# A change to a kernel

A Trainium2 kernel in raw Bass. Each change is traced through the code before it is run; then its result is given, and at the end why.

## The inputs

From the reference program:

~~~python
kernel_name = 'mk_adj_ffn_d2_adj_r2_a0d0bd'
~~~

The reference program's inputs, by name, type and shape:

~~~text
x: float32 [5000, 128]
adj: float32 [5000, 5000]
L0_gnn_h0: float32 [5000, 128]
L0_gnn_y: float32 [5000, 16]
L0_ffn_Wr: float32 [128, 8]
L0_ffn_W1s: float32 [128, 512]
L0_ffn_b1s: float32 [512]
L0_ffn_W2s: float32 [512, 128]
L0_ffn_b2s: float32 [128]
L0_ffn_W1p: float32 [8, 128, 512]
L0_ffn_b1p: float32 [8, 512]
L0_ffn_W2p: float32 [8, 512, 128]
L0_ffn_b2p: float32 [8, 128]
L1_gnn_weight: float32 [257, 128]
L1_gnn_bias: float32 [128]
L1_ffn_gate_w: float32 [128, 8]
L1_ffn_gate_b: float32 [8]
L1_ffn_W1: float32 [8, 128, 256]
L1_ffn_b1: float32 [8, 256]
L1_ffn_W2: float32 [8, 256, 128]
L1_ffn_b2: float32 [8, 128]
~~~

## The kernel

This version passes the check below. Parts that the changes do not touch are left out, as marked.

~~~python
from contextlib import ExitStack
import numpy as np
import concourse.bass as bass
from concourse import mybir
ALU = mybir.AluOpType
ACT = mybir.ActivationFunctionType
F32 = mybir.dt.float32
F32R = mybir.dt.float32r
BF16 = mybir.dt.bfloat16
U32 = mybir.dt.uint32
AX = mybir.AxisListType
N = 5000
P = 128
D = 128
CW = 512
CH = -(-N // CW)
NB = CH * CW // P
TB = CW // P
CLS = 16
E = 8
ALPHA = 0.1
L1_EPS = 1e-12
LN_EPS = 1e-5
LB = 4
LOADS = NB // LB
LAG = 2
STEPS = NB + LAG + 1
M_BUFS = 4
ADJ_BUFS = 5
H_BUFS = 3
ABS_BUFS = 8
GROUPS = P // 32
HID = (4, 2)
TILE = CW
REGION = CH * CW
TILES = (2 * CH * CW + E * (TILE - 1)) // TILE
SLOTS = E * REGION + TILE
LAST_ROW = E * REGION
ROW = D + 2
IDC, WTC = D, D + 1
XT_BUFS, WB_BUFS, YO_BUFS, YIN_BUFS = 4, 3, 2, 4
NO_ROW = 1e9
FAR = 1e30
REST_OF = tuple(E * (hid + 1) + 1 for hid in HID)
REST = sum(REST_OF)
BLOB = tuple(4 * D * hid - D * hid + D + hid for hid in HID)
def pairs_of(k):
    if k < 2:
        return list(range(k + 1))
    n = CH - 2
    half = [n // 2] if k - 2 < n // 2 else []
    return sorted([0, 1, k] + [(k - 2 + d) % n + 2 for d in list(range(1, n // 2)) + half])
PAIRS = [pairs_of(k) for k in range(CH)]
def load_order():
    loads, held, number = [], {}, {}
    for k in range(CH):
        for i in range(LOADS):
            for out in (False, True):
                l = i
                if out and k == 0:
# ... lines 61 to 72 left out
LOAD_ORDER = load_order()
SLOT_LOADS = [sum(ld[3] == slot for ld in LOAD_ORDER) for slot in range(5)]
LOAD_AT = {(k, l, out): (slot, 16 * n) for k, l, out, slot, n, _ in LOAD_ORDER}
A_AT = {"aggregate": 0, "residual": 9, "stats": 10, "var": 11, "power": 12, "norm": 13, "turn": 16, "copy": 17,
        "router": 19, "logits": 20, "top": (21, 22, 23), "weights": 26, "rank": 25, "place": 27, "scatter": 29,
        "high": 38, "low": 40, "up": (2, 11, 20, 29), "down": (4, 13, 22, 31), "add": 33}
Z_AT = {"bias": 1, "edge": 2, "aux": 3, "turn_aux": 7, "copy_aux": 9, "product": 10, "aggregate": 1, "residual": 11,
        "stats": 12, "var": 13, "power": 14, "norm": 16, "turn": 18, "copy": 19, "router": 20, "logits": 21,
        "top": (23, 25, 27), "exp": (23, 25, 27, 29), "weights": 33, "rank": 29, "place": 31, "scatter": 36}
def plain(k, b):
    return isinstance(k, int) and k == 0 or b % 4 == 3
SPLITS = NB - NB // 4
def split_at(b):
    return b // 4 * 3 + b % 4
def split_block(i):
    return i // 3 * 4 + i % 3
def width(k):
    return N - (CH - 1) * CW if isinstance(k, int) and k == CH - 1 else CW
def hidden_before(t):
    return HID[0] * min(t, TILES) + HID[1] * max(t - TILES, 0)
def kernel_body(nc, x_t, adj_in, adj_out, h0_t, y_t, wr0, w1s, b1_0, w2s, b2_0,
# ... lines 94 to 96 left out
    def sb(name, shape, dt=F32):
        t = ctx.enter_context(nc.sbuf_tensor(name, shape, dt))
        place[name] = nc.sbuf_base - int(np.prod(shape[1:])) * mybir.dt.size(dt)
        return t
    def over(name, shape, dt, old, offset=0):
        return nc.alloc_sbuf_tensor_at(name, shape, dt, offset=place[old] + offset)
    def psum(name):
        return ctx.enter_context(nc.psum_tensor(name, [P, CW], F32))
    def sem(name):
        return ctx.enter_context(nc.semaphore(name))
# ... lines 107 to 111 left out
    ring = sb("ring", [P, 5, LB * CW])
    ws1h = sb("ws1h", [P, HID[0] * P], F32R)
    ws1l = sb("ws1l", [P, HID[0] * P], F32R)
    ws2 = sb("ws2", [P, HID[0], D])
    wb = sb("wb", [P, WB_BUFS, BLOB[0]], F32R)
    xrow = sb("xrow", [P, TB, 2, ROW])
    xt = sb("xt", [P, XT_BUFS, TB, ROW])
    yo = sb("yo", [P, YO_BUFS, TB, D])
    m = sb("m", [P, M_BUFS, CW])
    h = sb("h", [P, H_BUFS, CW])
    mabs = sb("mabs", [P, ABS_BUFS, CW])
    aggf = sb("aggf", [P, CW])
    xnf = sb("xnf", [P, CW])
    xnfh = sb("xnfh", [P, CW], F32R)
    xnfl = sb("xnfl", [P, CW], F32R)
    ffn = sb("ffn", [P, CW])
    term = sb("term", [P, CW])
    aux = sb("aux", [P, TB, D])
    xnl = over("xnl", [P, CH * CW], F32R, "stage")
    hflat = h[:].rearrange("p b n -> p (b n)")
    whigh = over("whigh", [P, E * CW], F32R, "wb")
    wlow = over("wlow", [P, 4 * CW], F32R, "xt")
    xnh = ysta[:].rearrange("p (b d) -> p b d", b=NB)
    xnl_rows = xnl[:].rearrange("p (b d) -> p b d", b=NB)
    adj_over_wb = over("adj_over_wb", [P, 2, 4, CW], F32R, "wb")
    adj_over_m = over("adj_over_m", [P, 2, CW], F32R, "m", 2 * CW * 4)
    wgs = m[:, 0, 0:2 * D].rearrange("p (g o) -> p g o", g=2)
    wedge, wbias, auxf = m[:, 0, 2 * D:3 * D], m[:, 0, 3 * D:4 * D], m[:, 1, :]
    y_back = over("y_back", [P, YIN_BUFS, 2, CW], F32, "wb")
    y_last = ring[:].rearrange("p l n -> p (l n)").rearrange("p (j c n) -> p j c n", j=CH, c=2)
    absum = term
    passed = aggf[:, 0:TILES * E].rearrange("p (t e) -> p t e", e=E)
    shifted = aggf[:, CW - TILES * E:].rearrange("p (t e) -> p t e", e=E)
    over_limit = aggf[:, TILES * E:TILES * E + E * CH].rearrange("p (e c) -> p e c", e=E)
    stats0 = term[:, 0:NB * 6].rearrange("p (b s) -> p b s", b=NB)
    ident = sb("ident", [P, P])
    picks = sb("picks", [P, 64])
    groups = sb("groups", [P, 2])
    upper = sb("upper", [P, P], BF16)
    every = sb("every", [P, P], BF16)
    b1 = sb("b1", [P, (1 + E) * HID[0]])
# ... lines 153 to 202 left out
    def adj_part(low, b):
        i = split_at(b) % ADJ_BUFS
        return adj_over_wb[:, low, i, :] if i < 4 else adj_over_m[:, low, :]
    def xnl_chunk(c):
        return xnl[:, c * CW:(c + 1) * CW]
# ... lines 208 to 210 left out
    dbank = [psum("d0"), psum("d1")]
    misc = psum("misc")
    rows_dram = nc.dram_tensor("rows_scratch", [SLOTS, ROW], F32, kind="Internal").ap()
    blob_dram = [nc.dram_tensor(f"blob_scratch{i}", [E, P, BLOB[i]], F32, kind="Internal").ap() for i in range(2)]
    b2_dram = nc.dram_tensor("b2_scratch", [E, 2, D], F32, kind="Internal").ap()
    y_dram = [nc.dram_tensor(f"y_scratch{i}", [2 * P * NB, D], F32, kind="Internal").ap() for i in range(2)]
# ... lines 217 to 220 left out
    weights_landed = sem("weights_landed")
    up_landed, upz_landed = sem("up_landed"), sem("upz_landed")
    up_high, up_split = sem("up_high"), sem("up_split")
    b2_summed = sem("b2_summed")
    b2_turned, b2_copied, b2_written = sem("b2_turned"), sem("b2_copied"), sem("b2_written")
# ... lines 226 to 228 left out
    y_high, y_split = sem("y_high"), sem("y_split")
    ymov_landed = sem("ymov_landed")
    dve_carried, pool_carried, sp_carried = sem("dve_carried"), sem("pool_carried"), sem("sp_carried")
    setup_chain, setup_rstd = sem("setup_chain"), sem("setup_rstd")
    xn_ready = sem("xn_ready")
    ring_landed = [sem(f"ring_landed{i}") for i in range(7)]
    edges_read, redge_chain = sem("edges_read"), sem("redge_chain")
    cols_added, cols_made, groups_made = sem("cols_added"), sem("cols_made"), sem("groups_made")
    abs_copied = sem("abs_copied")
    graph_weights_landed, h0_landed = sem("graph_weights_landed"), sem("h0_landed")
    s_made, m_made, abs_made, abs_added = sem("s_made"), sem("m_made"), sem("abs_made"), sem("abs_added")
    rowsum_made, rl_chain = sem("rowsum_made"), sem("rl_chain")
    ffn_up, ffn_gelu, ffn_down, ffn_added = sem("ffn_up"), sem("ffn_gelu"), sem("ffn_down"), sem("ffn_added")
    xnf_high, xnf_split = sem("xnf_high"), sem("xnf_split")
    oh_made, rank_made, posn_read, idx_made = sem("oh_made"), sem("rank_made"), sem("posn_read"), sem("idx_made")
    top2_made, ex2_made, weights_made = sem("top2_made"), sem("ex2_made"), sem("weights_made")
    row_doubled, rows_scattered = sem("row_doubled"), sem("rows_scattered")
    rows_nulled = [sem(f"rows_nulled{i}") for i in range(3)]
    place_chain, table_chain, table_made = sem("place_chain"), sem("table_chain"), sem("table_made")
    xt_landed = [sem(f"xt_landed{i}") for i in range(XT_BUFS)]
    wb_landed = [sem(f"wb_landed{i}") for i in range(WB_BUFS)]
# ... lines 250 to 261 left out
    NAMES = ["agg_blocks", "aggf_made", "agg_turned", "mid_chain", "mid_var", "mid_rstd", "xnc_made", "xnc_turned",
             "xnf_made", "router_made", "lg_made", "router_chain", "exp_made", "top_chain", "weight_chain"]
    SA = {n: sem("a_" + n) for n in NAMES if n != "exp_made"}
    SZ = {n: sem("b_" + n) for n in NAMES}
    def wait(eng, s, value):
        if isinstance(value, int) and value <= 0:
            return
        eng.wait_ge(s, value)
    def carry(eng, s):
        eng.sem_inc(s, 1)
    def cols(chunk):
        return bass.ds(chunk * CW, CW)
    def blks(chunk):
        return bass.ds(chunk * TB, TB)
    def a_pipeline(eng, iteration):
        for k in range(CH):
            iteration(k, True, k >= 1, k >= 2)
        iteration(CH, False, True, True)
        iteration(CH + 1, False, False, True)
    def z_pipeline(eng, iteration):
        for k in range(3):
            iteration(k, True, k >= 1)
        with eng.Fori(3, CH - 1) as k:
            iteration(k, True, True)
        iteration(CH - 1, True, True)
        iteration(CH, False, True)
    def split_low(eng, low, raw, high):
        return eng.tensor_tensor(low, raw, high.bitcast(F32), ALU.subtract)
    YP = 2 * CW
    Y_PIECES = CH * CW // YP
    Y_BLOCKS = YP // P
    pick = [picks[:, 31 - c:63 - c] for c in range(2)]
    def slot_part(slot, b, n=CW):
        if slot < 5:
            return ring[:, slot, b * CW:b * CW + n]
        return stage[:, ((slot - 5) * LB + b) * CW:((slot - 5) * LB + b) * CW + n]
    def slot_whole(slot, n):
        whole = ring[:, slot, :] if slot < 5 else stage[:, (slot - 5) * LB * CW:(slot - 4) * LB * CW]
        return whole if n == CW else whole.rearrange("p (b c) -> p b c", c=CW)[:, :, 0:n]
    def adj_block(adj, k, l):
        n, whole = width(k), adj[k, :, l * LB * CW:(l + 1) * LB * CW]
        return whole if n == CW else whole.rearrange("p (b c) -> p b c", c=CW)[:, :, 0:n]
    def edges_done(k, l):
        return LB * (sum(len(PAIRS[c]) for c in range(k)) + PAIRS[k].index(l) + 1)
    def cols_done(k, l):
        return sum(c != i for c in range(k + 1) for i in PAIRS[c] if c < k or i <= l)
    def y_piece(c):
        raw = hflat[:, 0:YP] if c == 0 else stage[:, (c - 1) * YP:c * YP]
        return raw, slice(c * YP, (c + 1) * YP)
    def up_weights(i):
        if i == 0:
            return ffn[:], ws1h[:], ws1l[:]
        n = i - 1 if i <= E else i - 1 - E
        at, low = slice(n * CW, (n + 1) * CW), slice(n % 4 * CW, (n % 4 + 1) * CW)
        return stage[:, at], whigh[:, at], wlow[:, low]
    def z_landed(k, l):
        return 16 * (SLOT_LOADS[l % 5] + k * (LOADS // 5) + l // 5 + 1)
    def tile_layer(t):
        return 0 if t < TILES else 1
    def tile_part(t, what, hb=0):
        hid = HID[tile_layer(t)]
        at, n = {"high": (hb * D, D), "low": ((hid + hb) * D, D), "down": ((2 * hid + hb) * D, D),
                 "bias2": (3 * hid * D, D), "bias1": ((3 * hid + 1) * D + hb, 1)}[what]
        part = wb[:, t % WB_BUFS, at:at + n]
        return part if what in ("high", "low") else part.bitcast(F32)
    def tile_count(i, last):
        return len(range(i, last, YO_BUFS))
    def load_back(eng, dst, layer, j, landed):
        eng.dma_start(dst, y_dram[layer].rearrange("(c p b) d -> p c (b d)", c=2, p=P)[:, :, j * TB * D:(j + 1) * TB * D]
                      ).then_inc(landed, 16)
    block = ctx.enter_context(nc.Block())
    @block.sync
    def _(sp):
        def load_x(i):
            sp.dma_start(xres[:, i * 10:(i + 1) * 10, :], x_t[:, i * 10:(i + 1) * 10, :]).then_inc(x_landed[i], 16)
        def load_adj(k, l, out, slot, old):
            if old is not None:
                k0, l0, out0 = old
                if out0 and l0 != k0:
# ... lines 341 to 345 left out
            elif slot >= 5:
                sp.wait_ge(up_split, 1 + E + 4)
            sp.dma_start(slot_whole(slot, width(k)), adj_block(adj_out if out else adj_in, k, l)
                         ).then_inc(ring_landed[slot], 16)
        def load_next(count):
            for k, l, out, slot, n, old in LOAD_ORDER[load_next_at[0]:load_next_at[0] + count]:
                load_adj(k, l, out, slot, old)
            load_next_at[0] += count
        load_next_at = [0]
        def load_ymov(k, buf):
            wait(sp, s_made, (k - 1) * NB)
            wait(sp, ymov_landed, 64 * k)
            for dst, src in enumerate((0, 2, 1, 3)):
                sp.dma_start(ymov[32 * dst:32 * dst + 32, buf, :].bitcast(F32),
                             ysta[32 * src:32 * src + 32, cols(k)].bitcast(F32)
                             ).then_inc(ymov_landed, 16)
        def load_y(first, last, landed):
            n = (last - first) * YP
            dst = hflat[:, 0:YP] if first == 0 else stage[:, (first - 1) * YP:(last - 1) * YP]
            for g in range(4):
                sp.dma_start(dst[32 * g:32 * g + 32, :], y_t[:, first * YP:first * YP + n]).then_inc(landed, 16)
# ... lines 367 to 382 left out
        sp.dma_start(gateb[:], gate_b.to_broadcast([P, TB * E]).rearrange("p (t e) -> p t e", t=TB)
                     ).then_inc(small_landed, 16)
        for k in range(CH):
            if k:
                load_ymov(k, k % 2)
            for l in range(0 if k else 4, LOADS):
                load_next(2 if k and l in PAIRS[k] else 1)
                if k == 1 and l == 2:
                    sp.wait_ge(y_split, Y_PIECES)
                    sp.dma_start(ffn[:], w1s).then_inc(up_landed, 16)
                    sp.dma_start(stage[:, 0:E * CW].rearrange("p (e f) -> p e f", e=E), w1p.rearrange("e d f -> d e f")
                                 ).then_inc(up_landed, 16)
            if k == 1:
                sp.dma_start(ws2[:], w2s.rearrange("(k p) d -> p k d", p=P)).then_inc(weights_landed, 16)
        def load_tile(t):
            layer = tile_layer(t)
            row = sp.value_load(table[0:1, layer, 0, t % TILES:t % TILES + 1], min_val=0, max_val=LAST_ROW)
            wait(sp, ids_made, t - XT_BUFS + 1)
            wait(sp, yo_made, t - XT_BUFS + 1)
# ... lines 402 to 409 left out
        def z_load(k, l):
            wait(sp, SZ["agg_blocks"], k * NB + (l - 4) * LB)
            sp.dma_start(slot_whole(l % 5, width(k)), adj_block(adj_in, k, l)).then_inc(ring_landed[l % 5], 16)
        sp.wait_ge(edges_read, edges_done(CH - 1, CH - 1))
        sp.wait_ge(cols_added, cols_done(CH - 1, CH - 1))
# ... lines 415 to 417 left out
        sp.wait_ge(SA["agg_blocks"], CH * NB)
        sp.wait_ge(abs_made, CH * NB)
        sp.dma_start(wgs, wg[0:2 * D, :].rearrange("(g d) o -> d g o", g=2)).then_inc(graph_weights_landed, 16)
        sp.dma_start(wedge, wg[2 * D:2 * D + 1, :].to_broadcast([P, D])).then_inc(graph_weights_landed, 16)
# ... lines 422 to 456 left out
    def _(pe):
        def transposes(src, done):
            for t in range(TB):
                last = pe.transpose(misc[:, t * P:(t + 1) * P], src(t), ident[:])
            last.then_inc(done, 1)
        def shared_up(j, hb):
            if hb == 0:
                wait(pe, xnf_split, j + 1)
            wait(pe, ffn_gelu, j * HID[0] + hb)
            at, u = slice(hb * P, (hb + 1) * P), ubank[0]
            pe.matmul(u[:], ws1h[:, at], xnfh[:], start=True, stop=False)
            pe.matmul(u[:], ws1h[:, at], xnfl[:], start=False, stop=False)
            pe.matmul(u[:], ws1l[:, at], xnfh[:], start=False, stop=True).then_inc(ffn_up, 1)
        def shared_down(j, hb):
            n = hb % H_BUFS
            if hb == 0:
                wait(pe, ffn_added, j)
            wait(pe, ffn_gelu, j * HID[0] + hb + 1)
            for t in range(TB):
                last = pe.matmul(dbank[0][:, t * P:(t + 1) * P], h[:, n, t * P:(t + 1) * P], ws2[:, hb, :],
                                 start=hb == 0 and t == 0, stop=hb == HID[0] - 1, skip_group_check=True)
            last.then_inc(ffn_down, 1)
        def router(S, j, which):
            wait(pe, S["xnf_made"], j + 1)
            for t in range(TB):
                last = pe.matmul(misc[:, t * E:(t + 1) * E], xnf[:, t * P:(t + 1) * P], wr[:, which, :],
                                 start=True, stop=True)
            last.then_inc(S["router_made"], 1)
        def turn_norm(S, j):
            wait(pe, S["xnc_made"], j + 1)
            transposes(lambda t: xrow[:, t, 0, 0:D], S["xnc_turned"])
        def count_ranks(g):
            wait(pe, oh_made, g + 1)
            flat = oh[:].rearrange("p t e -> p (t e)")
            pe.matmul(misc[:, 0:TB * E], upper[:], flat, start=True, stop=False, skip_group_check=True)
            for d in range(1, TB):
                pe.matmul(misc[:, d * E:TB * E], every[:], flat[:, 0:(TB - d) * E], start=False, stop=False,
                          skip_group_check=True)
            for t in range(TB):
                last = pe.matmul(misc[:, TB * E:(TB + 1) * E], every[:], oh[:, t, :], start=False, stop=t == TB - 1,
                                 skip_group_check=True)
            last.then_inc(rank_made, 1)
        def turn_b2():
            pe.wait_ge(consts_set, 1)
            pe.wait_ge(small_landed, 16 * 7)
            pe.wait_ge(b2_summed, 1)
            pe.transpose(ubank[0][0:E, 0:P], b2sum[:], ident[:])
            pe.transpose(ubank[0][0:E, P:2 * P], b2z[:], ident[:]).then_inc(b2_turned, 1)
        def a_iteration(k, agg, mid, run_ffn):
            S, n = SA, width(k)
            for s in range(STEPS):
# ... lines 508 to 515 left out
                if run_ffn:
                    if isinstance(k, int) and k == 2 and s == 0:
                        pe.wait_ge(up_split, 1)
                        pe.wait_ge(weights_landed, 16)
                        pe.wait_ge(b2_copied, 1)
                    if s in A_AT["up"]:
                        shared_up(k - 2, A_AT["up"].index(s))
                if agg and LAG <= s < NB + LAG:
                    b = s - LAG
                    if b == 0:
# ... lines 526 to 528 left out
                    wait(pe, m_made, k * NB + b + 1)
                    pe.matmul(abank[:, 0:n], xn[:, b, :], m[:, b % M_BUFS, 0:n], start=b == 0, stop=b == NB - 1
                              ).then_inc(S["agg_blocks"], 1)
                if run_ffn and s in A_AT["down"]:
                    shared_down(k - 2, A_AT["down"].index(s))
                if isinstance(k, int) and k == 1 and s == 0:
                    turn_b2()
                if agg and s >= 6 and s % GROUPS == 2:
                    l = s // GROUPS - 1
                    if l < LOADS - 1:
                        add_abs(k, l)
                    if l in PAIRS[k] and l != k:
                        add_cols(k, l)
                    if l == LOADS - 1:
                        add_abs(k, l)
                if mid and s == 3:
                    j = k - 1
                    wait(pe, abs_copied, k)
                    wait(pe, posn_read, j)
                    if j == 0:
                        pe.wait_ge(groups_made, 1)
                    for t in range(TB):
                        last = pe.matmul(misc[:, 2 * t:2 * t + 2], absum[:, t * P:(t + 1) * P], groups[:],
                                         start=True, stop=True)
# ... lines 553 to 557 left out
                    wait(pe, S["aggf_made"], j + 1)
                    transposes(lambda t: aggf[:, t * P:(t + 1) * P], S["agg_turned"])
                if mid and s == A_AT["turn"]:
                    turn_norm(S, k - 1)
                if mid and s == A_AT["router"]:
                    router(S, k - 1, 0)
                if mid and s == A_AT["rank"]:
                    count_ranks(k - 1)
        def add_abs(k, g):
            wait(pe, abs_made, k * NB + (g + 1) * GROUPS)
            if g == 0:
                wait(pe, abs_copied, k)
                pe.wait_ge(consts_set, 1)
            for i in range(GROUPS):
                last = pe.matmul(dbank[1][32 * i:32 * i + 32, 0:width(k)], pick[0],
                                 mabs[:, (g * GROUPS + i) % ABS_BUFS, 0:width(k)],
                                 start=g == 0, stop=g == NB // GROUPS - 1)
            last.then_inc(abs_added, 1)
        def add_cols(k, l):
            slot, _ = LOAD_AT[k, l, True]
            pe.wait_ge(edges_read, edges_done(k, l))
            for i in range(GROUPS):
                last = pe.matmul(dbank[1][32 * i:32 * i + 32, 0:width(k)], pick[1], slot_part(slot, i, width(k)),
                                 start=False, stop=False)
            last.then_inc(cols_added, 1)
        a_pipeline(pe, a_iteration)
        def turn_in(t):
            pe.wait_ge(xt_landed[t % XT_BUFS], 16 * (t // XT_BUFS + 1))
            wait(pe, tile_low, t)
            for q in range(TB):
                last = pe.transpose(sbank[0][:, q * P:(q + 1) * P], xt[:, t % XT_BUFS, q, 0:D], ident[:])
            last.then_inc(tile_turned, 1)
        def tile_up_part(t, hb):
            n = hidden_before(t) + hb
            u = ubank[n % 2]
            if hb == 0:
                pe.wait_ge(tile_low, t + 1)
                pe.wait_ge(wb_landed[t % WB_BUFS], 16 * (t // WB_BUFS + 1))
            wait(pe, tile_gelu, n - 1)
            pe.matmul(u[:], tile_part(t, "high", hb), xnfh[:], start=True, stop=False)
            pe.matmul(u[:], tile_part(t, "high", hb), xnfl[:], start=False, stop=False)
            pe.matmul(u[:], tile_part(t, "low", hb), xnfh[:], start=False, stop=True).then_inc(tile_up, 1)
        def tile_down_part(t, hb):
            n, hid = hidden_before(t) + hb, HID[tile_layer(t)]
            if t == 0 and hb == 0:
                pe.wait_ge(ffn_added, CH)
            if t == 1 and hb == 0:
                pe.wait_ge(abs_copied, CH)
            if hb == 0:
                wait(pe, yb_made, t - 1)
# ... lines 608 to 613 left out
        def run_tiles(first, last):
            turn_in(first)
            for t in range(first, last):
                hid = HID[tile_layer(t)]
                for hb in range(hid):
                    tile_up_part(t, hb)
                    if hb >= 2:
                        tile_down_part(t, hb - 2)
                if t + 1 < last:
                    turn_in(t + 1)
                tile_down_part(t, hid - 2)
                tile_down_part(t, hid - 1)
        run_tiles(0, TILES)
        def z_iteration(k, agg, mid):
            S, n = SZ, width(k)
            for s in range(STEPS):
# ... lines 630 to 676 left out
    def _(act):
        def y_high_copy(c):
            act.wait_ge(yraw_landed[min(c, 2)], 16 * 4)
            raw, at = y_piece(c)
            act.copy(ysta[:, at], raw).then_inc(y_high, 1)
        def null_rows(k, e):
            nulls = yo[:].rearrange("p y t d -> p (y t d)")[:, 0:TB * ROW]
            done = rows_nulled[min(k, 2)]
            if e == 0:
                act.wait_ge(nulls_set, 1)
                if k > 2:
                    act.wait_ge(done, 16 * E * (k - 2))
            at = LAST_ROW if e == E else e * REGION + k * TILE
            act.dma_start(rows_dram[at:at + TILE, :].rearrange("(p q) d -> p (q d)", p=P), nulls).then_inc(done, 16)
        def up_high_copy(i):
            raw, high, low = up_weights(i)
            act.copy(high, raw).then_inc(up_high, 1)
        def store_high(layer):
            f = HID[layer] * D
            act.wait_ge(up_high, (1 + E, 1 + E + 4)[layer])
            act.dma_start(blob_dram[layer][:, :, 0:f].rearrange("e p f -> p e f"),
                          whigh[:, 0:E * f].bitcast(F32).rearrange("p (e f) -> p e f", f=f)).then_inc(high_written, 16)
        def store_low(layer, half):
            f = HID[layer] * D
            experts = slice(4 * half, 4 * half + 4) if layer == 0 else slice(0, E)
            act.wait_ge(up_split, (5 + 4 * half, 1 + E + 4)[layer])
            act.dma_start(blob_dram[layer][experts, :, f:2 * f].rearrange("e p f -> p e f"),
                          wlow[:].bitcast(F32).rearrange("p (e f) -> p e f", f=f)).then_inc(low_written, 16)
# ... lines 705 to 717 left out
        def copy_b2():
            act.wait_ge(b2_turned, 1)
            act.copy(b2rows[:, 0, :], ubank[0][0:E, 0:P])
            act.copy(b2rows[:, 1, :], ubank[0][0:E, P:2 * P]).then_inc(b2_copied, 1)
            act.wait_ge(b2_copied, 1)
            act.dma_start(b2_dram, b2rows[:]).then_inc(b2_written, 16)
        def copy_norm(S, j, g):
            wait(act, S["xnc_turned"], j + 1)
            wait(act, S["router_made"], j)
            if S is SA:
                wait(act, xnf_split, j)
            act.copy(xnf[:], misc[:]).then_inc(S["xnf_made"], 1)
            act.copy(xrow[:, :, 1, 0:D], xrow[:, :, 0, 0:D]).then_inc(row_doubled, 1)
        def a_iteration(k, agg, mid, run_ffn):
            j = k - 1
            for s in range(STEPS):
# ... lines 734 to 736 left out
                if isinstance(k, int) and k == 1:
                    if s == 2:
                        copy_b2()
                    if s == 20:
                        act.wait_ge(up_landed, 32)
                    if 20 <= s <= 20 + E:
                        up_high_copy(s - 20)
# ... lines 744 to 746 left out
                if isinstance(k, int) and k == 2:
                    if s == 2:
                        act.wait_ge(up_split, 1 + E // 2)
                        act.dma_start(stage[:, 0:E * HID[1] * D].rearrange("p (e f) -> p e f", e=E),
                                      w1_1.rearrange("e d f -> d e f")).then_inc(upz_landed, 16)
# ... lines 752 to 758 left out
                    if s == 30:
                        store_high(1)
                        store_low(1, 0)
                if agg and k > 1 and s % 4 == 0 and (k - 2) * NB // 4 + s // 4 < REST and s < NB:
                    if k == 2 and s == 0:
                        act.wait_ge(b2_written, 16)
                        act.wait_ge(small_landed, 16 * 7)
                    store_rest((k - 2) * NB // 4 + s // 4)
                if agg and s >= 6 and s % 4 == 2 and (s - 6) // 4 <= (E - 1 if k else E):
                    null_rows(k, (s - 6) // 4)
                if mid and s == A_AT["aggregate"]:
                    wait(act, SA["agg_blocks"], k * NB)
                    wait(act, SA["agg_turned"], j)
                    act.copy(aggf[:], abank[:]).then_inc(SA["aggf_made"], 1)
                if mid and s == 1:
                    act.wait_ge(abs_added, k * (NB // GROUPS))
                    wait(act, cols_added, cols_done(j, CH))
                    wait(act, rowsum_made, j)
                    act.copy(absum[:], dbank[1][:]).then_inc(abs_copied, 1)
                if run_ffn and s in A_AT["up"]:
                    i, hb = k - 2, A_AT["up"].index(s)
                    wait(act, ffn_up, i * HID[0] + hb + 1)
                    wait(act, ffn_down, i * HID[0] + (1 if hb >= H_BUFS else 0))
                    act.activation(h[:, hb % H_BUFS, :], ubank[0][:], ACT.Gelu, bias=b1[:, hb:hb + 1]
                                   ).then_inc(ffn_gelu, 1)
                if agg and 1 <= s <= NB:
                    b = s - 1
                    wait(act, m_made, k * NB + b + 1)
                    if b % GROUPS == 0:
                        wait(act, abs_added, k * (NB // GROUPS) + b // GROUPS + 1 - ABS_BUFS // GROUPS)
                    act.activation(mabs[:, b % ABS_BUFS, 0:width(k)], m[:, b % M_BUFS, 0:width(k)], ACT.Abs
                                   ).then_inc(abs_made, 1)
                if mid and s == A_AT["copy"]:
                    copy_norm(SA, j, j)
                if mid and s == A_AT["high"]:
                    wait(act, SA["xnf_made"], j + 1)
                    if run_ffn:
                        wait(act, ffn_up, (k - 1) * HID[0])
                    act.copy(xnfh[:], xnf[:]).then_inc(xnf_high, 1)
        y_high_copy(0)
        a_pipeline(act, a_iteration)
        act.wait_ge(ffn_down, CH * HID[0])
        def tile_high_part(t):
            act.wait_ge(tile_turned, t + 1)
            wait(act, tile_up, hidden_before(t))
            act.copy(xnfh[:], sbank[0][:]).then_inc(tile_high, 1)
        def run_tiles(first, last):
            tile_high_part(first)
            for t in range(first, last):
                for hb in range(HID[tile_layer(t)]):
                    n = hidden_before(t) + hb
                    act.wait_ge(tile_up, n + 1)
                    wait(act, tile_down, n + 1 - H_BUFS)
                    act.activation(h[:, n % H_BUFS, :], ubank[n % 2][:], ACT.Gelu, bias=tile_part(t, "bias1", hb)
                                   ).then_inc(tile_gelu, 1)
                if t + 1 < last:
                    tile_high_part(t + 1)
        run_tiles(0, TILES)
        act.wait_ge(s_made, CH * NB)
        def back_norm(c):
            act.wait_ge(back_shift, c + 1)
            for b in range(c * TB, (c + 1) * TB):
                last = act.activation(xn[:, b, :], xres[:, b, :], ACT.Identity, bias=shift_n[:, b:b + 1],
                                      scale=rstd[:, b:b + 1])
            last.then_inc(back_made, 1)
        def z_iteration(k, agg, mid):
            j = k - 1
            for s in range(STEPS):
# ... lines 827 to 834 left out
                if agg and s < NB and not plain(k, s):
# ... lines 836 to 840 left out
                    elif not (isinstance(k, int) and k == 1):
                        wait(act, SZ["agg_blocks"], (k - 1) * NB + split_block(i - ADJ_BUFS + SPLITS) + 1)
                    act.copy(adj_part(0, s)[:, 0:width(k)], slot_part(l % 5, s % LB, width(k))).then_inc(adj_high, 1)
                if mid and s == Z_AT["aggregate"]:
                    wait(act, SZ["agg_blocks"], k * NB)
# ... lines 846 to 868 left out
    def _(dve):
        def norm_stats(src, chain):
            carry(dve, dve_carried)
            for t in range(TB):
                last = dve.bn_stats(stats[:, t, :], src(t))
            last.then_inc(chain, 1)
        def norm_var(at, chain, done, var_ready):
            dve.wait_ge(chain, done + 1)
            carry(dve, dve_carried)
            for t in range(TB):
                last = dve.bn_aggr(mv[:, at + t, :], stats[:, t, :])
            last.then_inc(chain, 1)
            dve.wait_ge(chain, done + 2)
            dve.tensor_scalar(vareps[:, at:at + TB], mv[:, at:at + TB, 1], LN_EPS, None, ALU.add
                              ).then_inc(var_ready, 1)
        def norm_apply(at, src, dst, rstd_ready, count, done):
            dve.wait_ge(rstd_ready, count)
            for t in range(TB):
                last = dve.tensor_scalar(dst(t), src(t), mv[:, at + t, 0:1], rstd[:, at + t:at + t + 1],
                                         ALU.subtract, ALU.mult)
            last.then_inc(done, 1)
        def rows_of(j):
            return lambda t: xres[:, bass.ds(j * TB + t, 1), :].rearrange("p o d -> p (o d)")
        def spread(r):
            return r[:].unsqueeze(2).to_broadcast([P, TB, E])
        def router_logits(S, j, biased):
            wait(dve, S["router_made"], j + 1)
            wait(dve, weights_made, CH + j if S is SZ else j)
            v = misc[:, 0:TB * E].rearrange("p (t e) -> p t e", t=TB)
            if biased:
                dve.tensor_tensor(lg[:], v, gateb[:], ALU.add).then_inc(S["router_chain"], 1)
            else:
                dve.tensor_copy(lg[:], v).then_inc(S["router_chain"], 1)
            wait(dve, S["router_chain"], 2 * j + 1)
            dve.tensor_reduce(red2[:], lg[:], AX.X, ALU.max).then_inc(S["router_chain"], 1)
            wait(dve, S["router_chain"], 2 * j + 2)
            dve.tensor_tensor(lg[:], lg[:], spread(red2), ALU.subtract).then_inc(S["lg_made"], 1)
        TOP_STEPS = 9
        def top_two(S, j, g, part):
            count = [(0, 4, 6)[part]]
            def step(ins):
                count[0] += 1
                ins.then_inc(S["top_chain"], 1)
                dve.wait_ge(S["top_chain"], TOP_STEPS * j + count[0])
# ... lines 913 to 935 left out
            def step(ins):
                count[0] += 1
                ins.then_inc(S["weight_chain"], 1)
                dve.wait_ge(S["weight_chain"], steps * j + count[0])
# ... lines 940 to 957 left out
            def step(ins, at):
                ins.then_inc(place_chain, 1)
                dve.wait_ge(place_chain, 5 * g + at)
# ... lines 961 to 971 left out
        def router_parts(S, at, s, j, g, biased):
            if s == at["logits"]:
                router_logits(S, j, biased)
            for part in range(3):
                if s == at["top"][part]:
                    top_two(S, j, g, part)
            if s == at["place"]:
                place_rows(g)
            if s == at["weights"]:
                row_weights(S, j, g)
        table_steps = [0]
        def make_table(layer):
            def step(ins):
                table_steps[0] += 1
                ins.then_inc(table_chain, 1)
                dve.wait_ge(table_chain, table_steps[0])
            def over_tiles(r):
                return r.unsqueeze(1).to_broadcast([P, TILES, E])
# ... lines 990 to 1015 left out
        def tile_low_part(t):
            dve.wait_ge(tile_high, t + 1)
            dve.tensor_tensor(xnfl[:], sbank[0][:], xnfh[:].bitcast(F32), ALU.subtract).then_inc(tile_low, 1)
# ... lines 1019 to 1031 left out
        def run_tiles(first, last):
            tile_low_part(first)
            for t in range(first, last):
                if t + 1 < last:
                    tile_low_part(t + 1)
                tile_out(t)
        def input_stats(i, part):
            if part == 0:
                dve.wait_ge(x_landed[i], 16)
            for b in (i * 10 + 2 * part, i * 10 + 2 * part + 1):
                last = dve.bn_stats(stats0[:, b, :], xres[:, b, :])
            if part == 4:
                last.then_inc(setup_chain, 1)
        def input_var(i):
            piece = slice(i * 10, i * 10 + 10)
            dve.wait_ge(setup_chain, 3 * i + 1)
            for b in range(i * 10, i * 10 + 10):
                last = dve.bn_aggr(mv[:, b, :], stats0[:, b, :])
            last.then_inc(setup_chain, 1)
            dve.wait_ge(setup_chain, 3 * i + 2)
            dve.tensor_scalar(vareps[:, piece], mv[:, piece, 1], LN_EPS, None, ALU.add).then_inc(setup_chain, 1)
        def input_norm(i, part):
            dve.wait_ge(setup_rstd, i + 1)
            for b in (i * 10 + 2 * part, i * 10 + 2 * part + 1):
                last = dve.tensor_scalar(xn[:, b, :], xres[:, b, :], mv[:, b, 0:1], rstd[:, b:b + 1],
                                         ALU.subtract, ALU.mult)
            last.then_inc(xn_ready, 1)
        def y_low(c):
            dve.wait_ge(y_high, c + 1)
            raw, at = y_piece(c)
            split_low(dve, ysta[64:128, at], raw[64:128, :], ysta[64:128, at]).then_inc(y_split, 1)
        def up_low(i):
            raw, high, low = up_weights(i)
            dve.wait_ge(up_high, i + 1)
            if i > 4:
                dve.wait_ge(low_written, 16 if i <= E else 32)
            split_low(dve, low, raw, high).then_inc(up_split, 1)
        dve.memset(rpart[:], 0.0).then_inc(redge_chain, 1)
        dve.wait_ge(redge_chain, 1)
        y_low(0)
        for part in range(5):
            input_stats(0, part)
        input_var(0)
        def a_iteration(k, agg, mid, run_ffn):
            S, at = SA, A_AT
            for s in range(STEPS):
# ... lines 1078 to 1086 left out
                if isinstance(k, int) and k == 1 and 24 <= s <= 24 + E // 2:
                    if s == 24:
                        dve.wait_ge(consts_set, 1)
                        dve.wait_ge(small_landed, 16 * 7)
                        dve.wait_ge(up_landed, 32)
                    up_low(s - 24)
                if isinstance(k, int) and k == 2 and 4 <= s < 4 + E // 2:
# ... lines 1094 to 1105 left out
                if agg and s < NB:
                    l = s // LB
                    if s % LB == 0:
                        dve.wait_ge(ring_landed[LOAD_AT[k, l, False][0]], LOAD_AT[k, l, False][1])
                    wait(dve, s_made, k * NB + s + 1)
                    wait(dve, S["agg_blocks"], k * NB + s + 1 - M_BUFS)
                    wait(dve, abs_made, k * NB + s + 1 - M_BUFS)
                    dve.tensor_tensor(m[:, s % M_BUFS, 0:width(k)], sbank[s % 2][:, 0:width(k)],
                                      slot_part(LOAD_AT[k, l, False][0], s % LB, width(k)), ALU.mult).then_inc(m_made, 1)
                b = s - 1 if k else s - 8
                if agg and 0 <= b < NB and b // LB in PAIRS[k]:
# ... lines 1117 to 1162 left out
                if run_ffn and s == at["add"]:
# ... lines 1164 to 1166 left out
                    dve.tensor_tensor(xres[:, blks(i), :], xres[:, blks(i), :],
                                      dbank[0][:].rearrange("p (t d) -> p t d", t=TB), ALU.add).then_inc(ffn_added, 1)
                if mid:
                    router_parts(S, at, s, k - 1, k - 1, False)
# ... lines 1171 to 1177 left out
        def back_add(c):
            xs = xres[:, c * TB:(c + 1) * TB, :]
            dve.wait_ge(yback_landed[c % YIN_BUFS], 16 * (c // YIN_BUFS + 1))
            dve.wait_ge(ffn_added, CH)
            for i in range(2):
                if i:
                    dve.wait_ge(back_chain, 4 * c + 1)
                dve.tensor_tensor(xs, xs, y_back[:, c % YIN_BUFS, i, :].rearrange("p (t d) -> p t d", t=TB), ALU.add
                                  ).then_inc(back_chain, 1)
            dve.wait_ge(back_chain, 4 * c + 2)
            norm_stats(lambda t: xres[:, c * TB + t, :], back_chain)
            norm_var(c * TB, back_chain, 4 * c + 2, back_var)
        def back_norm(c):
            at = slice(c * TB, (c + 1) * TB)
            dve.wait_ge(back_rstd, c + 1)
            dve.scalar_tensor_tensor(shift_n[:, at], mv[:, at, 0], -1.0, rstd[:, at], ALU.mult, ALU.mult
                                     ).then_inc(back_shift, 1)
        def back_split(c):
            dve.wait_ge(back_high, c + 1)
            split_low(dve, xnl_chunk(c), xn[:, c * TB:(c + 1) * TB, :].rearrange("p b d -> p (b d)"),
                      ysta[:, c * CW:(c + 1) * CW]).then_inc(back_low, 1)
        def z_iteration(k, agg, mid):
            S, at = SZ, Z_AT
            for s in range(STEPS):
# ... lines 1202 to 1212 left out
                if agg and s < NB and not plain(k, s):
# ... lines 1214 to 1217 left out
                    split_low(dve, adj_part(1, s)[:, 0:width(k)], slot_part(l % 5, s % LB, width(k)),
                              adj_part(0, s)[:, 0:width(k)]).then_inc(adj_low, 1)
                if mid and s == at["bias"]:
                    xs = xres[:, blks(k - 1), :]
# ... lines 1222 to 1265 left out
    def _(pool):
# ... lines 1267 to 1276 left out
        def input_power(i):
            pool.wait_ge(setup_chain, 3 * i + 3)
            piece = slice(i * 10, i * 10 + 10)
            pool.tensor_tensor(rstd[:, piece], vareps[:, piece], mhalf[:, piece], ALU.pow).then_inc(setup_rstd, 1)
# ... lines 1281 to 1293 left out
        def power(at, var_ready, done, count):
            wait(pool, var_ready, count)
            pool.tensor_tensor(rstd[:, at:at + TB], vareps[:, at:at + TB], mhalf[:, 0:TB], ALU.pow).then_inc(done, 1)
        def scatter_rows(layer, g, i):
            t, c = divmod(i, 2)
            if i == 0:
# ... lines 1300 to 1302 left out
                if layer == 0 and isinstance(g, int) and g < 2:
                    pool.wait_ge(rows_nulled[g], 16 * (1 + E if g == 0 else E))
                elif layer == 0:
                    wait(pool, rows_nulled[2], 16 * E * (g - 1))
                carry(pool, pool_carried)
# ... lines 1308 to 1310 left out
        def scatter_tile(t):
            layer, buf = tile_layer(t), t % YO_BUFS
            pool.wait_ge(yo_made, t + 1)
            for q in range(TB):
                pool.indirect_dma_start(
                    out=y_dram[layer], out_offset=bass.IndirectOffsetOnAxis(ap=ids[:, buf, q:q + 1], axis=0),
                    in_=yo[:, buf, q, :], in_offset=None, bounds_check=2 * P * NB - 1, oob_is_err=False
                    ).then_inc(y_scattered[buf], 16)
        def a_iteration(k, agg, mid, run_ffn):
            for s in range(STEPS):
                if isinstance(k, int) and k == 0 and s % 10 == 7 and s < 30:
                    input_power(s // 10 + 1)
                if mid and s == A_AT["power"]:
                    power(0, SA["mid_var"], SA["mid_rstd"], k)
                if agg and s == 12:
                    wait(pool, SA["mid_chain"], 4 * (k - 1) + 1)
                    carry(pool, pool_carried)
                    pool.dma_start(aux[:], h0_t[:, blks(k), :]).then_inc(h0_landed, 16)
                if mid and s == A_AT["top"][2] + 1:
                    j = k - 1
                    wait(pool, top2_made, j + 1)
                    wait(pool, weights_made, j)
# ... lines 1333 to 1336 left out
        for t in range(TILES):
            scatter_tile(t)
        def z_iteration(k, agg, mid):
            for s in range(STEPS):
                if isinstance(k, int) and k == 0 and s % TB == 0 and s // TB < CH:
# ... lines 1342 to 1358 left out
def kernel(**inputs):
# ... lines 1360 to 1364 left out
    def rows(v):
        full = np.zeros((pad, v.shape[1]), v.dtype)
        full[:N] = v
        return np.ascontiguousarray(full.reshape(NB, P, -1).transpose(1, 0, 2))
    def columns(v):
        full = np.zeros((pad, pad), v.dtype)
        full[:N, :N] = v
        return np.ascontiguousarray(full.reshape(NB, P, CH, CW).transpose(2, 1, 0, 3).reshape(CH, P, NB * CW))
    y_pad = np.zeros((P // 4, pad), a["L0_gnn_y"].dtype)
    y_pad[:CLS, :N] = a["L0_gnn_y"].T
    def per_partition(*parts):
        return np.ascontiguousarray(np.concatenate([v.reshape(-1, P) for v in parts]).T)
    arrays = {
# ... lines 1378 to 1392 left out
        "gate_b": np.tile(a["L1_ffn_gate_b"], TB).reshape(1, -1),
# ... lines 1394 to 1400 left out
    for name, v in arrays.items():
        feed[f"in_{name}"] = np.ascontiguousarray(v)
        args.append(nc.dram_tensor(f"in_{name}", v.shape, _mybir.dt.from_np(v.dtype), kind="ExternalInput").ap())
    args.append(nc.dram_tensor("out_x", [P, NB, D], _mybir.dt.float32, kind="ExternalOutput").ap())
# ... lines 1405 to 1409 left out
~~~

## The check

Each version is built for the chip and then run in the instruction-level simulator with its race detector on. The run must end, and the outputs must be finite and agree with the reference within bounds. A version can fail by a data race, a semaphore race, a deadlock, NaN or inf, wrong values, a read of memory that it has not written, or a refusal by the build. The simulator fills memory that was never written with NaN and refuses most reads of bytes that still belong to an earlier tile. The race detector takes semaphore waits and drains, with what follows from them, as order. Queue order serves between TensorE's matmuls and transposes, except in the row-tile case below; on another engine it does not order a compute instruction's write after an earlier compute instruction's read, whatever the distance. It also counts as data races, when nothing orders them, two engines on one PSUM bank and 32-partition quadrant, reads included; two matmuls from different row tiles of one tiling mode into one bank and quadrant; and two Pool instructions in which different Q7 cores both read or both write the same 16 partitions, the cores being counted from each operand's start partition. A wait on an engine's compute instruction covers its earlier compute instructions. Most reads of SBUF or PSUM bytes last written under another tensor's name are refused, padding included.

## Change 1, to the kernel above

~~~diff
--- before.py
+++ after.py
@@ -28,8 +28,11 @@
 M_BUFS = 4
 ADJ_BUFS = 5
 H_BUFS = 3
-ABS_BUFS = 8
 GROUPS = P // 32
+POOL_ABS = [0, 1] + list(range(2, NB, 2))
+PE_ABS = [b for b in range(NB) if b not in POOL_ABS]
+QUADS = (len(PE_ABS) + 1) // GROUPS
+ABS_BUFS, POOL_BUFS = 6, 2
 HID = (4, 2)
 TILE = CW
 REGION = CH * CW
@@ -119,7 +122,7 @@
     yo = sb("yo", [P, YO_BUFS, TB, D])
     m = sb("m", [P, M_BUFS, CW])
     h = sb("h", [P, H_BUFS, CW])
-    mabs = sb("mabs", [P, ABS_BUFS, CW])
+    mabs = sb("mabs", [P, ABS_BUFS + POOL_BUFS, CW])
     aggf = sb("aggf", [P, CW])
     xnf = sb("xnf", [P, CW])
     xnfh = sb("xnfh", [P, CW], F32R)
@@ -140,6 +143,7 @@
     y_back = over("y_back", [P, YIN_BUFS, 2, CW], F32, "wb")
     y_last = ring[:].rearrange("p l n -> p (l n)").rearrange("p (j c n) -> p j c n", j=CH, c=2)
     absum = term
+    acc = ffn
     passed = aggf[:, 0:TILES * E].rearrange("p (t e) -> p t e", e=E)
     shifted = aggf[:, CW - TILES * E:].rearrange("p (t e) -> p t e", e=E)
     over_limit = aggf[:, TILES * E:TILES * E + E * CH].rearrange("p (e c) -> p e c", e=E)
@@ -237,6 +241,7 @@
     abs_copied = sem("abs_copied")
     graph_weights_landed, h0_landed = sem("graph_weights_landed"), sem("h0_landed")
     s_made, m_made, abs_made, abs_added = sem("s_made"), sem("m_made"), sem("abs_made"), sem("abs_added")
+    acc_added = sem("acc_added")
     rowsum_made, rl_chain = sem("rowsum_made"), sem("rl_chain")
     ffn_up, ffn_gelu, ffn_down, ffn_added = sem("ffn_up"), sem("ffn_gelu"), sem("ffn_down"), sem("ffn_added")
     xnf_high, xnf_split = sem("xnf_high"), sem("xnf_split")
@@ -535,12 +540,10 @@
                     turn_b2()
                 if agg and s >= 6 and s % GROUPS == 2:
                     l = s // GROUPS - 1
-                    if l < LOADS - 1:
-                        add_abs(k, l)
                     if l in PAIRS[k] and l != k:
                         add_cols(k, l)
-                    if l == LOADS - 1:
-                        add_abs(k, l)
+                    if l and (l % 2 == 0 or l == LOADS - 1):
+                        add_abs(k, (l - 1) // 2)
                 if mid and s == 3:
                     j = k - 1
                     wait(pe, abs_copied, k)
@@ -564,21 +567,27 @@
                 if mid and s == A_AT["rank"]:
                     count_ranks(k - 1)
         def add_abs(k, g):
-            wait(pe, abs_made, k * NB + (g + 1) * GROUPS)
-            if g == 0:
-                wait(pe, abs_copied, k)
+            blocks = PE_ABS[g * GROUPS:(g + 1) * GROUPS]
+            wait(pe, abs_made, k * NB + blocks[-1] + 1)
+            if k == 0 and g == 0:
                 pe.wait_ge(consts_set, 1)
             for i in range(GROUPS):
-                last = pe.matmul(dbank[1][32 * i:32 * i + 32, 0:width(k)], pick[0],
-                                 mabs[:, (g * GROUPS + i) % ABS_BUFS, 0:width(k)],
-                                 start=g == 0, stop=g == NB // GROUPS - 1)
+                if i < len(blocks):
+                    part = mabs[:, PE_ABS.index(blocks[i]) % ABS_BUFS, 0:width(k)]
+                else:
+                    pe.wait_ge(acc_added, (k + 1) * (len(POOL_ABS) - 1))
+                    part = acc[:, 0:width(k)]
+                last = pe.matmul(dbank[1][32 * i:32 * i + 32, 0:width(k)], pick[0], part,
+                                 start=k == 0 and g == 0, stop=g == QUADS - 1)
             last.then_inc(abs_added, 1)
         def add_cols(k, l):
             slot, _ = LOAD_AT[k, l, True]
             pe.wait_ge(edges_read, edges_done(k, l))
+            if l == 0:
+                wait(pe, abs_copied, k)
             for i in range(GROUPS):
                 last = pe.matmul(dbank[1][32 * i:32 * i + 32, 0:width(k)], pick[1], slot_part(slot, i, width(k)),
-                                 start=False, stop=False)
+                                 start=l == 0, stop=False)
             last.then_inc(cols_added, 1)
         a_pipeline(pe, a_iteration)
         def turn_in(t):
@@ -771,7 +780,7 @@
                     wait(act, SA["agg_turned"], j)
                     act.copy(aggf[:], abank[:]).then_inc(SA["aggf_made"], 1)
                 if mid and s == 1:
-                    act.wait_ge(abs_added, k * (NB // GROUPS))
+                    act.wait_ge(abs_added, k * QUADS)
                     wait(act, cols_added, cols_done(j, CH))
                     wait(act, rowsum_made, j)
                     act.copy(absum[:], dbank[1][:]).then_inc(abs_copied, 1)
@@ -784,10 +793,20 @@
                 if agg and 1 <= s <= NB:
                     b = s - 1
                     wait(act, m_made, k * NB + b + 1)
-                    if b % GROUPS == 0:
-                        wait(act, abs_added, k * (NB // GROUPS) + b // GROUPS + 1 - ABS_BUFS // GROUPS)
-                    act.activation(mabs[:, b % ABS_BUFS, 0:width(k)], m[:, b % M_BUFS, 0:width(k)], ACT.Abs
-                                   ).then_inc(abs_made, 1)
+                    if b == 0:
+                        wait(act, abs_added, k * QUADS)
+                        if k == 2:
+                            act.wait_ge(up_split, 1)
+                        into = acc
+                    elif b in POOL_ABS:
+                        n = POOL_ABS.index(b) - 1
+                        wait(act, acc_added, k * (len(POOL_ABS) - 1) + n + 1 - POOL_BUFS)
+                        into = mabs[:, ABS_BUFS + n % POOL_BUFS, :]
+                    else:
+                        n = PE_ABS.index(b)
+                        wait(act, abs_added, k * QUADS + ((n - ABS_BUFS) // GROUPS + 1 if n >= ABS_BUFS else 0))
+                        into = mabs[:, n % ABS_BUFS, :]
+                    act.activation(into[:, 0:width(k)], m[:, b % M_BUFS, 0:width(k)], ACT.Abs).then_inc(abs_made, 1)
                 if mid and s == A_AT["copy"]:
                     copy_norm(SA, j, j)
                 if mid and s == A_AT["high"]:
@@ -1320,6 +1339,13 @@
             for s in range(STEPS):
                 if isinstance(k, int) and k == 0 and s % 10 == 7 and s < 30:
                     input_power(s // 10 + 1)
+                b = s - 2
+                if agg and b in POOL_ABS[1:]:
+                    n = k * (len(POOL_ABS) - 1) + POOL_ABS.index(b) - 1
+                    pool.wait_ge(abs_made, k * NB + b + 1)
+                    wait(pool, acc_added, n)
+                    pool.tensor_tensor(acc[:, 0:width(k)], mabs[:, ABS_BUFS + (POOL_ABS.index(b) - 1) % POOL_BUFS, 0:width(k)],
+                                       acc[:, 0:width(k)], ALU.add).then_inc(acc_added, 1)
                 if mid and s == A_AT["power"]:
                     power(0, SA["mid_var"], SA["mid_rstd"], k)
                 if agg and s == 12:
~~~

### Trace

1. The diff, hunk by hunk.
- Constants: `POOL_ABS` = 0, 1, 2, 4, ..., 38 (21 blocks); `PE_ABS` = 3, 5, ..., 39 (19 blocks); `QUADS` = 20 // 4 = 5; `ABS_BUFS` = 6 and `POOL_BUFS` = 2.
- `mabs` gets 6 + 2 buffers.
- `acc = ffn`: a second Python name for the tensor `ffn`.
- New semaphore `acc_added`.
- PE schedule: `add_cols` comes first, and `add_abs` runs only for l = 2, 4, 6, 8, 9.
- `add_abs` reads odd blocks plus `acc`; start flags and the `abs_copied` wait change. `add_cols` takes both over at l = 0.
- ACT: the `absum` copy waits on `k * QUADS`; block destinations become `acc`, pool buffers or PE buffers.
- Pool: 20 in-place adds into `acc` per chunk, counted by `acc_added`.

2. Sizes and operands. `mabs` held 8 buffers before and holds 8 now, and `acc` allocates nothing. The Pool add has two fp32 SBUF inputs and an fp32 SBUF output over 128 partitions; GpSimd may read and write SBUF, and PSUM is not touched. All three operands start at partition 0, so each Q7 core keeps to its own 16 partitions. The matmul with `acc` as moving operand matches the `mabs` form. Legal.

3. PE group count. `l and (l % 2 == 0 or l == LOADS - 1)` gives l = 2, 4, 6, 8, 9, so g = (l-1)//2 = 0, 1, 2, 3, 4. Groups: [3,5,7,9], [11,13,15,17], [19,21,23,25], [27,29,31,33], [35,37,39] plus `acc`. That makes five increments of `abs_added` per chunk, which agrees with `QUADS`. The last group is issued at s = 42 and waits for `abs_made` at 40k + 40 and `acc_added` at 20(k+1). There are 20 Pool adds per chunk, so the count is reached.

4. Does the bank start correctly? For k = 0, `PAIRS[0]` is [0] and l != k excludes it, so no `add_cols` runs; `add_abs(0, 0)` starts each of the four quadrants once. For k = 1 `PAIRS` is [0, 1], and for later k it also contains 0, so `add_cols(k, 0)` at s = 6 starts all four quadrants before `add_abs(k, 0)` at s = 14. The Trainium skill's PSUM page says that a first matmul clears the bits of the bank by the quadrants it writes, so each quadrant needs its own start, and each gets one. The wait on `abs_copied` at k sits before that start, and later PE writes follow it on the queue. Clean.

5. Buffer reuse on ACT. PE buffers: n = 6 (block 15) waits for 5k + 1, after group 0 has read n = 0..3; n = 9 needs buffer 3, still group 0; n = 10 (block 23) waits for 5k + 2; n = 18 (block 39) waits for 5k + 4. For n < 6 the wait is 5k, so the whole prior chunk has been read. Pool buffers: block 1 has n = 0, block 2 has n = 1, block 4 has n = 2 and waits for `acc_added` at 20k + 1, when the Pool has finished with buffer 0. Block 38 has n = 19 and waits for 20k + 18. Each reuse is covered.

6. Order among ACT, Pool and PE on `acc`. Block 0 of chunk k waits for `abs_added` at 5k, which follows the PE read of the previous chunk, itself after all Pool adds. The first Pool add waits for `abs_made` at 40k + 2, covering blocks 0 and 1. Each later add waits for `acc_added` at n, covering the in-place dependency. These three engines are ordered among themselves.

7. Do the new waits block? ACT block 15 at s = 16 needs group 0 (PE s = 14); block 23 needs group 1 (s = 22); block 31 needs group 2 (s = 30); block 39 needs group 3 (s = 38). At s = 38 PE needs m block 36, for which DVE needs only `abs_made` through block 32. No cycle shows in the printed lines. Some Pool waits in `scatter_rows` are left out.

8. Who else touches the bytes of `ffn`? SP, in its k = 1, l = 2 trip: `sp.wait_ge(y_split, Y_PIECES)` and then `sp.dma_start(ffn[:], w1s).then_inc(up_landed, 16)`. `up_weights(0)` returns `ffn[:], ws1h[:], ws1l[:]`. ACT reads it in `up_high_copy(0)` at k = 1, s = 20, after `up_landed` reaches 32. DVE reads it in `up_low(0)` at k = 1, s = 24, after `up_high` reaches 1, and raises `up_split`. So `ffn` must hold w1s from the DMA until that DVE read, in the middle of chunk 1.

9. What does `acc` do in chunk 1? The guard on the new write is `if k == 2: act.wait_ge(up_split, 1)`, so only chunk 2 waits for the weights to be consumed. In chunk 1, block 0 goes to `acc` at ACT s = 1 after only `m_made` at 41 and `abs_added` at 5. The Pool then rewrites all 512 columns for blocks 1, 2, 4, ..., 38, which is s = 3 to 40.

10. Could some printed wait separate the DMA from this? The DMA waits for `y_split`, which DVE raises from ACT's copies of y, and for nothing counted by `acc_added` or by chunk 1's last `abs_added`. Slot waits inside `load_adj` are partly left out. Even if they delayed the DMA past chunk 0's final `acc` read, chunk 1 remains. The DMA must land before ACT's s = 20 can pass, while ACT's block 0 is at s = 1 and the last Pool adds lie beyond ACT's s = 20. A landing before block 0 would lose w1s; one after it would lose the sum. Neither ACT's block 0 nor the Pool adds wait for `up_landed`.

11. The readers give a second case. DVE's `up_low(0)` reads `ffn` after `up_high`. The Pool add for block 24 waits for `abs_made` at 65 and for `acc_added`; neither follows from `up_split`. DVE's m block 24 comes at its own s = 24, after `up_low(0)` in the printed order, but Pool adds for blocks 20 or 22 need only earlier m blocks. Nothing orders their writes against the DVE read, nor the SP write against the adds. ACT's read of `ffn` for `ws1h` at s = 20 is likewise unordered with the Pool adds near blocks 16 and 18.

12. Weighing. Counts, banks and buffer reuse close. The alias of `acc` with `ffn` during chunk 1 does not: a DMA write, ACT and DVE reads, and ACT and Pool writes share the bytes with no semaphore between them. The values would also be wrong, in `ws1h`/`ws1l` or in the absolute sums, but the unordered accesses are met before outputs are compared. The forecast is a data race on `ffn` in chunk 1, present on every schedule.

Verdict before the run: it fails with a data race (chance of passing: 3 in 100).

### Result

The version failed with a data race.

~~~text
RaceCondition: Single-core race (core 0)
WRITE(ffn) without proper synchronization with prior op READ(ffn) which is PE instruction #100, but this WRITE is only synchronized with PE instructions through #93. The current op is SDMA packets on HWDGE queue of SP (qSPDynamicHW) engines 0,1,2,3,4,5,6,7,8,9,10,11,12,13,14,15 (#47 on engine 0).
Prior Instruction I-2552 :  PE Matmult wait:S[acc_added]>=20 out=[dt.float32@d1_set+49152:[[512, 32], [1, 512]]] in=[dt.float32@ffn_set:[[512, 128], [1, 512]], dt.float32@picks_set+31:[[64, 128], [1, 32]]] start_tensor_calc=False stop_tensor_calc=True tile_size=(128, 32) tile_position=(0, 96)  update:S[abs_added]++1
Current Instruction I-120 :  SP DMACopy wait:S[y_split]>=5 out=[dt.float32@ffn_set:[[512, 128], [1, 512]]] in=[dt.float32@in_w1s_set:[[512, 128], [1, 512]]] queue=qSPDynamicHW mode=Copy oob_is_err=True cce_op=AluOpType.bypass single_packet=False ant_dge_precooked=True  update:S[up_landed]+=16
~~~

## Trying a fix

Steps 8 to 10 found this alias. The prior READ(ffn) is PE #100, chunk 0's acc matmul waiting for acc_added 20; the WRITE is SP's w1s DMA, waiting only for y_split 5 and ordered after PE through #93. Since chunk 1 needs both values, acc needs separate bytes.

~~~diff
--- before.py
+++ after.py
@@ -33,5 +33,5 @@
 PE_ABS = [b for b in range(NB) if b not in POOL_ABS]
 QUADS = (len(PE_ABS) + 1) // GROUPS
-ABS_BUFS, POOL_BUFS = 6, 2
+ABS_BUFS, POOL_BUFS = 5, 2
 HID = (4, 2)
 TILE = CW
@@ -123,5 +123,5 @@
     m = sb("m", [P, M_BUFS, CW])
     h = sb("h", [P, H_BUFS, CW])
-    mabs = sb("mabs", [P, ABS_BUFS + POOL_BUFS, CW])
+    mabs = sb("mabs", [P, ABS_BUFS + POOL_BUFS + 1, CW])
     aggf = sb("aggf", [P, CW])
     xnf = sb("xnf", [P, CW])
@@ -144,5 +144,5 @@
     y_last = ring[:].rearrange("p l n -> p (l n)").rearrange("p (j c n) -> p j c n", j=CH, c=2)
     absum = term
-    acc = ffn
+    acc = mabs[:, ABS_BUFS + POOL_BUFS, :]
     passed = aggf[:, 0:TILES * E].rearrange("p (t e) -> p t e", e=E)
     shifted = aggf[:, CW - TILES * E:].rearrange("p (t e) -> p t e", e=E)
@@ -796,6 +796,4 @@
                     if b == 0:
                         wait(act, abs_added, k * QUADS)
-                        if k == 2:
-                            act.wait_ge(up_split, 1)
                         into = acc
                     elif b in POOL_ABS:
~~~

The sum now lives in buffer 7 of mabs, whose total stays 8, and of the two ffn holds only the weights. With five PE buffers, n = 9 (block 21) waits for group 1, which needs only n up to 7; blocks 29 and 37 likewise wait for groups 2 and 3, so no cycle shows. The up_split guard has no purpose left. The remaining risk is a left-out line that names mabs or counts abs_added the old way. Chance of passing: 85 in 100.

The patched version passed the check.

The run confirms that the race is gone; the patched version was not run on a chip. The patch cures the fault by giving `acc` bytes of its own. It gives up one PE buffer: ACT's block 13 now waits for group 0 and block 21 for group 1, where they waited for the prior chunk and for group 0. Dropping the `k == 2` guard was not tested alone.

## Why change 1 failed

The rule, that a wait or what follows from it must order a write after an earlier read on another engine, is the check's. SP's wait on `y_split` counts only DVE's y splits, and nothing in it follows from a PE read of `acc`.

In the earlier passing kernel `ffn` had no `acc` writes or reads, so no such pair arose.

A chip would be harmed too (not run). In chunk 1 `acc` is rewritten from block 0 on, while w1s must survive until ACT's s = 20 and DVE's s = 24. The code offers no order that keeps both.

The trace in hindsight. The forecast before the first run was right. Step 8 decided it by finding the w1s DMA on `ffn`. Step 9 showed that chunk 1 starts rewriting `acc` with no wait for the weights to be consumed, and step 10 that the DMA's wait on `y_split` ignores `acc`.

Step 12, "a data race on `ffn` in chunk 1", misses the reported pair: the read belongs to chunk 0, the DMA to SP's k = 1 trip. Step 10 mentioned that read but left it open behind left-out `load_adj` lines; the message settles it.

Step 11, "neither follows from `up_split`", is false in effect for block 24: `abs_made` at 65 follows `m_made` at 65, which DVE issues after `up_low(0)`, so that add is ordered after the DVE read. Blocks 20 and 22 lack that order, as stated.

Step 11's "nor the SP write against the adds" is false for blocks 20 and 22, and step 10's "Neither ACT's block 0 nor the Pool adds wait for `up_landed`" is false in effect for the adds from block 20 on. ACT waits for `up_landed` at 32 at its s = 20, before it makes block 20 at s = 21, and those adds wait for `abs_made` at 61 or more. Block 0 and the adds up to block 18 lack that order. Step 12's "with no semaphore between them" is too wide for the same reason: `up_landed` also orders the DMA before the ACT and DVE reads of `ffn`, and only some of the pairs are unordered.

The wrong values named in steps 10 and 12 were not run; the patched version has no such sharing.

To carry over. When a change gives an existing tensor a second job under a new Python name, list every DMA and engine access to the old name, and check that each one's waits cover the new reads and writes in every chunk, the one before the staging DMA included.
